# A change to a kernel

A Trainium2 kernel in raw Bass. Each change is traced through the code before it is run; then its result is given, and at the end why.

## The inputs

From the reference program:

~~~python
kernel_name = 'mk_audio_tower_d1_tok_audfeat512_r4_81dd2d'
~~~

The reference program's inputs, by name, type and shape:

~~~text
x: float32 [32, 125, 24]
L0_tok_W: float32 [128, 120]
L0_tok_b: float32 [128]
L0_tok_gamma: float32 [128]
L0_tok_beta: float32 [128]
L0_attn_Wq: float32 [128, 128]
L0_attn_bq: float32 [128]
L0_attn_Wk: float32 [128, 128]
L0_attn_bk: float32 [128]
L0_attn_Wv: float32 [128, 128]
L0_attn_bv: float32 [128]
L0_attn_Wo: float32 [128, 128]
L0_attn_bo: float32 [128]
L0_ffn_gate_w: float32 [16, 128]
L0_ffn_re_w1: float32 [16, 128, 512]
L0_ffn_re_b1: float32 [16, 512]
L0_ffn_re_w2: float32 [16, 512, 128]
L0_ffn_re_b2: float32 [16, 128]
L0_ffn_se_w1: float32 [2, 128, 512]
L0_ffn_se_b1: float32 [2, 512]
L0_ffn_se_w2: float32 [2, 512, 128]
L0_ffn_se_b2: float32 [2, 128]
~~~

## The kernel

This version passes the check below. Parts that the changes do not touch are left out, as marked.

~~~python
from contextlib import ExitStack
import concourse.bass as bass
from concourse import mybir
P = 128
F32 = mybir.dt.float32
ALU = mybir.AluOpType
ACT = mybir.ActivationFunctionType
AX = mybir.AxisListType
COLUMNS = [("tok_b", 1), ("tok_gamma", 1), ("tok_beta", 1), ("bk", 2), ("b1", 8), ("bv", 1)]
WIDE = [("wk", 256), ("wqv", 256), ("wo", 128), ("gate", 16), ("ident", 128), ("head_of", 16),
        ("before", 128), ("every", 128), ("before_e", 256), ("bq", 128), ("numbers", 136), ("item_no", 128),
        ("spare_no", 136), ("difference", 128)]
# ... lines 13 to 23 left out
def build(nc, xT, tok_w, columns, wide, rows, re_w1, re_w2, se_w1, se_w2, re_b2, se_b2, re_b1, out):
    D, B, T = xT.shape
    CTX = tok_w.shape[0] // D
    S = T - CTX + 1
    C = tok_w.shape[1]
    H, DH = 8, 16
    HP = 2 * DH
    G = H * HP // P
    E, _, F = re_w1.shape
# ... lines 33 to 35 left out
    K = 4
    CB = 4
    NCH = B // CB
    QR = P // CB
    CW = CB * S
    N = B * S
    TS = P
# ... lines 43 to 53 left out
    with ExitStack() as ctx:
        def sb(name, shape):
            return ctx.enter_context(nc.sbuf_tensor(name, shape, F32))
        def sem(name):
            return ctx.enter_context(nc.semaphore(name))
# ... lines 59 to 65 left out
        xt_all = sb("xt_all", [P, B, S])
        store = sb("store", [P, B * C])
        hid_t = store[:, 0:B * S].rearrange("p (b s) -> p b s", b=B)
        x2_all = store[0:S, :].rearrange("p (b c) -> p b c", b=B)
        y_all = sb("y_all", [S, B, C])
# ... lines 71 to 74 left out
        st_all = sb("st_all", [S, B, 6])
        mean1 = sb("mean1", [S, B])
        mean2 = sb("mean2", [S, B])
        half_gap = sb("half_gap", [S, B])
        std1 = sb("std1", [S, B])
        rstd1 = sb("rstd1", [S, B])
        std2 = sb("std2", [S, B])
        rstd2 = sb("rstd2", [S, B])
        shift2 = sb("shift2", [S, B])
# ... lines 84 to 108 left out
        BE = B * E
        pick = w_flat[0:S, 0:K * BE].rearrange("s (k b e) -> s k b e", k=K, b=B)
        logits, left, hit = (w_flat[0:S, (K + n) * BE:(K + n + 1) * BE].rearrange("s (b e) -> s b e", b=B)
# ... lines 112 to 114 left out
        chosen = h_flat[0:S, 0:BE].rearrange("s (b e) -> s b e", b=B)
        counts, upto = (h_flat[0:S, n * BE:(n + 1) * BE].rearrange("s (e b) -> s e b", e=E) for n in (1, 2))
        top = sb("top", [S, B, 8])
        place = ctx.enter_context(nc.sbuf_tensor("place", [S, B, 8], mybir.dt.uint32))
        expert_k = sb("expert_k", [S, K, B])
# ... lines 120 to 122 left out
        gate_v = sb("gate_v", [S, K, B])
# ... lines 124 to 148 left out
        shared = x2_all
        back = w_flat[0:S, 0:8 * K * C].rearrange("s (n b k c) -> s n b k c", n=4, b=2, k=K)
        tokens = nc.dram_tensor("tokens", [N, C], F32, kind="Internal").ap()
        results = nc.dram_tensor("results", [1 + K * N + NT * TS, C], F32, kind="Internal").ap()
        ident = wide_sb[:, wide_at["ident"][0]:wide_at["ident"][1]]
        ident_s = ident[0:S, 0:S]
# ... lines 155 to 157 left out
        gate_w = wide_sb[:, wide_at["gate"][0]:wide_at["gate"][1]]
        head_of = wide_sb[:, wide_at["head_of"][0]:wide_at["head_of"][1]].rearrange("p (g h) -> p g h", g=G)
        before = wide_sb[0:S, wide_at["before"][0]:wide_at["before"][0] + S]
        every = wide_sb[0:S, wide_at["every"][0]:wide_at["every"][0] + S]
        before_e = wide_sb[0:S, wide_at["before_e"][0]:wide_at["before_e"][1]].rearrange("p (e f) -> p e f", e=E)
        numbers = wide_sb[:, wide_at["numbers"][0]:wide_at["numbers"][1]]
# ... lines 164 to 167 left out
        bo = rows_sb[0:1, row_at["bo"][0]:row_at["bo"][1]]
        ones = rows_sb[0:1, row_at["ones"][0]:row_at["ones"][0] + S]
        def column(name, n=0):
# ... lines 171 to 176 stand in the diff
        tokw_in = sem("tokw_in")
        params_in = sem("params_in")
        w_in = sem("w_in")
# ... lines 180 to 192 left out
        var1 = sem("var1")
        std1_ok = sem("std1_ok")
        rstd1_ok = sem("rstd1_ok")
        ln_step = sem("ln_step")
        ln_sum = sem("ln_sum")
        h2_kept = sem("h2_kept")
# ... lines 199 to 231 left out
        h2_mv = sem("h2_mv")
        var2 = sem("var2")
        std2_ok = sem("std2_ok")
        rstd2_ok = sem("rstd2_ok")
        x2_sb = sem("x2_sb")
        shift_ok = sem("shift_ok")
        x2_act = sem("x2_act")
        x2t_psum = sem("x2t_psum")
        x2t_sb = sem("x2t_sb")
        lg_psum = sem("lg_psum")
        lg_sb = sem("lg_sb")
        top_sb = sem("top_sb")
        place_sb = sem("place_sb")
        expert_sb = sem("expert_sb")
        pick_sb = sem("pick_sb")
# ... lines 247 to 249 left out
        gstep = sem("gstep")
        diff_sb = sem("diff_sb")
        g_diff = sem("g_diff")
# ... lines 253 to 260 left out
        chosen_ok = sem("chosen_ok")
# ... lines 262 to 281 left out
        part = sem("part")
# ... lines 283 to 288 left out
        def after(eng, s, n, most=B, per=1):
            n = count(n, most)
            if n is not None:
                eng.wait_ge(s, n * per if per != 1 else n)
# ... lines 293 to 336 left out
        def _(sp):
            steps = xT.rearrange("d b t -> d (b t)")
# ... lines 339 to 354 left out
            with sp.Fori(0, NCH) as c:
                sp.wait_ge(x2_sb, c * 2 + 2)
                sp.wait_ge(x2_act, c * 2 + 2)
                sp.dma_start(tokens.rearrange("(b s) c -> s b c", s=S)[:, bass.ts(c, CB), :],
                             x2_all[:, bass.ts(c, CB), :]).then_inc(tokens_out, 16)
# ... lines 360 to 374 left out
            with sp.Fori(0, NCH) as c:
                sp.wait_ge(y_done, c + 1)
                sp.dma_start(out.rearrange("b t c -> t b c")[:, bass.ts(c, CB), :],
                             y_all[:, bass.ts(c, CB), :]).then_inc(stored, 16)
            sp.wait_ge(stored, 16 * NCH)
        W_ALL = 16 * (E // 4 * (1 + FB) + 3)
        @block.gpsimd
        def _(pool):
# ... lines 383 to 389 left out
            def residual(b, p):
# ... lines 391 to 394 left out
                if lives(b - 5):
                    pool.wait_ge(h2_sb, b - 4)
                    nc.gpsimd.tensor_copy(y_all[:, b - 5, :], h2[:, 1 - p, :]).then_inc(h2_kept, 1)
# ... lines 398 to 400 left out
            for k in range(K):
                nc.gpsimd.tensor_tensor(pick[:, k, :, :], pick[:, k, :, :],
                                        gate_v[:, k, :].unsqueeze(2).broadcast_to([S, B, E]),
                                        ALU.mult).then_inc(weighed, 1)
            pool.wait_ge(weighed, 2)
            nc.gpsimd.tensor_tensor(comb[:, :, 0:E], pick[:, 0, :, :], pick[:, 1, :, :], ALU.add).then_inc(comb_ok, 1)
            for k in range(2, K):
                pool.wait_ge(weighed, k + 1)
                pool.wait_ge(comb_ok, k - 1)
                nc.gpsimd.tensor_tensor(comb[:, :, 0:E], comb[:, :, 0:E], pick[:, k, :, :],
                                        ALU.add).then_inc(comb_ok, 1)
            pool.wait_ge(tokens_out, 16 * NCH)
# ... lines 413 to 431 left out
        def _(pe):
            pe.wait_ge(tokw_in, 32)
            windows = frames.rearrange("p (b t) -> p b t", b=B)
            def tok_chunk(c, p):
                after(pe, tok_sb, c - 1, NCH)
                nc.tensor.matmul(ps[:, p, 0:CW], tokw_sb[:, :], windows[:, c * CB:(c + 1) * CB, 0:S],
                                 start=True, stop=True).then_inc(tok_psum, 1)
            for c in range(NCH):
                if c % (NCH // 2) == 0:
                    pe.wait_ge(frames_in[c // (NCH // 2)], 16 * CTX)
                tok_chunk(c, c % 2)
            pe.wait_ge(params_in, 32)
            for c in range(NCH):
                pe.wait_ge(yt_sb, c + 1)
                after(pe, y_sb, c - 1)
                for s in range(CB):
                    mm = nc.tensor.transpose(ps[0:S, 2 + c % 2, s * C:(s + 1) * C],
                                             yt[:, c % 2, s * S:(s + 1) * S], ident)
                mm.then_inc(y_psum, 1)
            nc.tensor.matmul(ps[0:1, M1, 0:C], column("bv"), wo, start=True, stop=False)
            nc.tensor.matmul(ps[0:1, M1, 0:C], ones[0:1, 0:1], bo, start=False, stop=True).then_inc(bo_psum, 1)
# ... lines 453 to 458 stand in the diff
                    for s, n, per in ((x_t_sb, x, 1), (k_sb, k, G), (q_t_sb, q, 1), (o_t_sb, o, 1)):
                        if n is not None:
                            after(pe, s, n, per=per)
# ... lines 462 to 465 left out
                def scores(half):
# ... lines 467 to 472 left out
                    for j in (2 * half, 2 * half + 1):
                        for g in range(G):
                            rows_j = slice(HP * j, HP * j + HP)
                            mm = nc.tensor.matmul(ps[0:S, j, g * S:(g + 1) * S], q_t[rows_j, (r + 1) % 2, g, :],
                                                  k_t[rows_j, (r + 1) % 4, g, :], start=True, stop=True)
                    mm.then_inc(s_psum, 1)
                def turn_prob(half):
# ... lines 480 to 485 left out
                    for n in range(4):
                        mm = nc.tensor.transpose(ps[0:S, 4 + half, n * S:(n + 1) * S],
                                                 prob[:, r % 2, half, n, :], ident_s)
                    mm.then_inc(p_t_psum, 1)
                def outputs(g):
# ... lines 491 to 495 left out
                    mm = nc.tensor.matmul(ps[:, 4 + g, 0:4 * S],
                                          v_pad[:, r, 4 * g:4 * g + 4, :].rearrange("s h d -> s (h d)"),
                                          probs[:, g, :, :], start=True, stop=True)
                    if g == G - 1:
                        mm.then_inc(pv_psum, 1)
                scores(0)
                if lives(i + 2):
                    b = i + 2
                    after(pe, k_sb, b + 1, per=G)
                    m1_free(*((None, None, None, b - 3) if steady else (b, b, b - 3, b - 3)))
                    nc.tensor.matmul(ps[0:S, M1, 0:2 * C], xlnt[:, r % 2, :], wqv,
                                     start=True, stop=True).then_inc(qv_psum, 1)
                    for g in range(G):
                        mm = nc.tensor.matmul(ps[0:S, M1, 2 * C:2 * C + H], k_t[:, (r + 2) % 4, g, :],
                                              head_of[:, g, :], start=(g == 0), stop=(g == G - 1))
                    mm.then_inc(ks_psum, 1)
                turn_prob(0)
                if lives(i + 3):
                    b = i + 3
                    pe.wait_ge(x_ln, b + 1)
                    m0_free(*((None, None, None, b - 4) if steady else (b, b, b - 1, b - 4)))
                    nc.tensor.transpose(ps[:, M0, 0:S], xln[:, (r + 3) % 2, :], ident_s).then_inc(x_t_psum, 1)
                scores(1)
                turn_prob(1)
                if lives(i - 1):
                    b = i - 1
                    pe.wait_ge(o_low, b + 1)
                    pe.wait_ge(o_high, b + 1)
                    m1_free(*((b + 4, b + 4, None, None) if steady else (b + 4, b + 4, b, b)))
# ... lines 525 to 530 stand in the diff
                    m0_free(*((None, None, None, None) if steady else (None, b, b - 1, b - 4)))
                    for g in range(G):
                        mm = nc.tensor.matmul(ps[:, M0, g * S:(g + 1) * S], wk[:, g, :], xlnt[:, (r + 3) % 2, :],
                                              start=True, stop=True)
                    mm.then_inc(k_psum, 1)
                outputs(0)
                if lives(i + 2):
                    b = i + 2
                    pe.wait_ge(q_scaled, b + 1)
                    m0_free(*((None, b + 2, None, None) if steady else (b + 2, b + 2, b, b - 3)))
                    for g in range(G):
                        mm = nc.tensor.transpose(ps[:, M0, g * S:(g + 1) * S],
                                                 qpad[:, r % 2, g * 4:(g + 1) * 4, :].rearrange("s h d -> s (h d)"),
                                                 ident_s)
                    mm.then_inc(q_t_psum, 1)
                if lives(i - 1):
                    b = i - 1
                    pe.wait_ge(o_sb, b + 1)
                    m0_free(*((None, None, None, None) if steady else (b + 5, b + 5, b + 3, b)))
# ... lines 550 to 555 stand in the diff
                    pe.wait_ge(o_t_sb, b + 1)
                    m1_free(*((None, None, None, None) if steady else (b + 4, b + 4, b + 1, b)))
                    nc.tensor.matmul(ps[0:S, M1, 0:C], o_t[:, (r + 3) % 2, :], wo,
                                     start=True, stop=True).then_inc(pr_psum, 1)
            slots(pe, slot)
            def up(c, e, fb):
                after(pe, f1_sb, c * (SH * FB) + (e * FB + fb - FB + 1), 10 ** 6)
                nc.tensor.matmul(ps[:, fb, 0:CW], w1_sb[:, e, fb * P:(fb + 1) * P],
                                 xt_all[:, bass.ts(c, CB), :], start=True, stop=True).then_inc(f1_psum, 1)
            def down(c, of):
                for s in of:
                    for e in range(SH):
# ... lines 568 to 571 left out
                        for fb in range(FB):
                            mm = nc.tensor.matmul(ps[0:S, 4, s * C:(s + 1) * C], act_t[:, e, fb, s * S:(s + 1) * S],
                                                  w2_sb[:, e, fb, :], start=(e == 0 and fb == 0),
                                                  stop=(e == SH - 1 and fb == FB - 1))
                if of[-1] == CB - 1:
                    mm.then_inc(f2_psum, 1)
            def chunk(c, between=None):
                for e in range(SH):
                    for fb in range(FB):
                        up(c, e, fb)
# ... lines 582 to 603 stand in the diff
                flat = chosen[:, :, :].rearrange("s b e -> s (b e)")
                nc.tensor.matmul(ps[0:S, 7, 0:B * E], every, flat, start=True, stop=True).then_inc(ranks_psum, 1)
                nc.tensor.matmul(ps[0:S, 6, 0:B * E], before, flat, start=True, stop=True).then_inc(ranks_psum, 1)
# ... lines 607 to 614 left out
            def item_step(n, p):
                pe.wait_ge(sign_sb, n + 1)
                pe.wait_ge(hot_sb, n + 1)
                start = isinstance(n, int) and n == 0
                stop = isinstance(n, int) and n == K * B - 1
# ... lines 620 to 627 left out
            def slot(i, r):
# ... lines 629 to 633 left out
                if has(i + 1):
# ... lines 635 to 640 left out
                    for fb in range(FB):
                        mm = nc.tensor.matmul(ps[:, 2 + q % 2, fb * TS:(fb + 1) * TS], w_t[:, q % 4, fb * P:(fb + 1) * P],
                                              xg_t[:, q % 4, :], start=True, stop=True)
                    mm.then_inc(up_psum, 1)
                if has(i):
                    pe.wait_ge(up_sb, i + 1)
                    after(pe, yg_sb, i - 1, NT)
                    for fb in range(FB):
                        at = F + FB + fb * C
                        mm = nc.tensor.matmul(ps[:, 4 + r % 2, 0:C], hg_t[:, r % 4, fb, :], w_t[:, r % 4, at:at + C],
                                              start=(fb == 0), stop=(fb == FB - 1))
                    mm.then_inc(down_psum, 1)
            slots_of_tiles(pe, slot)
            pe.wait_ge(yg_sb, NT)
            def turn_weights(m):
                pe.wait_ge(cb_sb, m + 1)
                after(pe, cbt_sb, m, 10 ** 6)
                for p in range(2):
                    mm = nc.tensor.transpose(ps[:, 5, p * S:(p + 1) * S],
                                             comb_b[:, p, :, :].rearrange("s b e -> s (b e)"), ident_s)
                mm.then_inc(cbt_psum, 1)
# ... lines 662 to 678 left out
        def _(act):
# ... lines 680 to 683 left out
            for c in range(NCH):
                act.wait_ge(tok_psum, c + 1)
                nc.scalar.activation(hid_t[:, c * CB:(c + 1) * CB, :].rearrange("p b s -> p (b s)"),
                                     ps[:, c % 2, 0:CW], ACT.Relu, bias=column("tok_b")).then_inc(tok_sb, 1)
            act.wait_ge(bn_var, 1)
            nc.scalar.activation(bn_t[:, 1:2], bn_t[:, 0:1], ACT.Sqrt).then_inc(bn_std, 1)
            act.wait_ge(bn_step, 5)
            for c in range(NCH + 1):
                if c < NCH:
                    after(act, y_psum, c - 1)
                    nc.scalar.activation(yt[:, c % 2, :], hid_t[:, c * CB:(c + 1) * CB, :].rearrange("p b s -> p (b s)"),
                                         ACT.Identity, scale=bn_t[:, 2:3], bias=bn_t[:, 3:4]).then_inc(yt_sb, 1)
                if c > 0:
                    act.wait_ge(y_psum, c)
                    nc.scalar.copy(y_all[:, (c - 1) * CB:c * CB, :].rearrange("s b c -> s (b c)"),
                                   ps[0:S, 3 - c % 2, 0:CB * C]).then_inc(y_sb, 1)
            act.wait_ge(var1, 1)
            nc.scalar.activation(std1[:, :], rstd1[:, :], ACT.Sqrt).then_inc(std1_ok, 1)
            act.wait_ge(params_in, 32)
            act.wait_ge(bo_psum, 1)
# ... lines 704 to 710 stand in the diff
                        act.wait_ge(s_sub, 2 * b + half + 1)
                        x = prob[:, (r + 1) % 2, half, :, :]
                        nc.scalar.activation(x, x, ACT.Exp).then_inc(s_exp, 1)
                def keep_prob_t(half):
                    b = i
                    if lives(b):
                        act.wait_ge(p_t_psum, 2 * b + half + 1)
                        after(act, pv_psum, b - 1)
                        nc.scalar.copy(prob_t[:, r % 2, half, :, :].rearrange("s n t -> s (n t)"),
                                       ps[0:S, 4 + half, 0:4 * S]).then_inc(p_t_sb, 1)
                keep_prob_t(0)
                if lives(i + 3):
# ... lines 723 to 725 left out
                    nc.scalar.copy(xlnt[:, (r + 3) % 2, :], ps[:, M0, 0:S]).then_inc(x_t_sb, 1)
                exp(0)
                keep_prob_t(1)
                if lives(i + 3):
# ... lines 730 to 732 left out
                    for g in range(G):
                        nc.scalar.activation(k_t[:, (r + 3) % 4, g, :], ps[:, M0, g * S:(g + 1) * S], ACT.Relu,
                                             bias=column("bk", g)).then_inc(k_sb, 1)
                if lives(i + 2):
                    b = i + 2
                    act.wait_ge(q_t_psum, b + 1)
                    after(act, o_t_psum, b - 2)
# ... lines 740 to 751 stand in the diff
                    after(act, o_psum, b - 1)
                    for j in LOW:
                        rows_j = slice(HP * j, HP * j + HP)
# ... lines 755 to 776 stand in the diff
            def exp_picked():
                act.wait_ge(g_diff, NCH + 1)
                nc.scalar.activation(gate_v[:, :, :], gate_v[:, :, :], ACT.Exp).then_inc(g_exp, 1)
            def mean(c):
                act.wait_ge(f2_psum, c + 1)
                nc.scalar.activation(shared[:, bass.ts(c, CB), :].rearrange("s b c -> s (b c)"),
                                     ps[0:S, 4, 0:CB * C], ACT.Copy, scale=1.0 / SH).then_inc(shared_sb, 1)
            def chunk(c):
# ... lines 785 to 788 left out
                mean(c)
            act.wait_ge(tokens_out, 16 * NCH)
# ... lines 791 to 793 left out
            mean(0)
            for n in range(FB):
                gelu(1, 0, n)
            def item_step(n, p):
                act.wait_ge(rows_ok, 1)
                after(act, items_psum, n - 3, K * B)
                nc.scalar.activation(row_sign[:, p, :], numbers[0:S, 0:TS], ACT.Sign,
                                     bias=row_bias[:, bass.ds(n, 1)]).then_inc(sign_sb, 1)
# ... lines 802 to 805 left out
            def slot(i, r):
                if has(i + 1):
# ... lines 808 to 810 left out
                    for fb in range(FB):
                        g = nc.scalar.activation(hg_t[:, q % 4, fb, :], ps[:, 2 + q % 2, fb * TS:(fb + 1) * TS], ACT.Gelu,
                                                 bias=w_t[:, q % 4, F + fb:F + fb + 1])
                    g.then_inc(up_sb, 1)
            slots_of_tiles(act, slot)
            def last_chunk(m):
                act.wait_ge(cbt_psum, m + 1)
                after(act, b2_psum, 2 * m, 10 ** 6)
                nc.scalar.copy(comb_t[:, :, :].rearrange("p n s -> p (n s)"), ps[:, 5, 0:2 * S]).then_inc(cbt_sb, 1)
                chunk(m + PRE)
            last_chunk(0)
            with act.Fori(1, NCH // 2) as m:
                last_chunk(m)
            for c in range(PRE + NCH // 2, NCH):
                chunk(c)
        @block.vector
        def _(dve):
            v = nc.vector
            dve.wait_ge(tokw_in, 32)
            for c in range(NCH):
# ... lines 831 to 833 left out
            dve.wait_ge(tok_stats, NCH)
# ... lines 835 to 837 left out
            v.tensor_scalar(bn_t[:, 0:1], bn_mv[:, 1:2], BN_EPS, None, ALU.add).then_inc(bn_var, 1)
            dve.wait_ge(bn_std, 1)
            v.reciprocal(bn_t[:, 2:3], bn_t[:, 1:2]).then_inc(bn_step, 1)
            dve.wait_ge(bn_step, 2)
            v.tensor_tensor(bn_t[:, 2:3], bn_t[:, 2:3], column("tok_gamma"), ALU.mult).then_inc(bn_step, 1)
            dve.wait_ge(bn_step, 3)
            v.scalar_tensor_tensor(bn_t[:, 3:4], bn_mv[:, 0:1], bn_t[:, 2:3], column("tok_beta"),
# ... lines 845 to 873 stand in the diff
                    scores = ps[0:S, 2 * half:2 * half + 2, 0:G * S].rearrange("s j (g t) -> s j g t", g=G)
                    return scores, smax[:, (r + 1) % 2, half, :].rearrange("s (j g) -> s j g", g=G)
                def find_max(half):
                    if scored:
                        dve.wait_ge(s_psum, 2 * (i + 1) + half + 1)
                        scores, top4 = row_max(half)
                        v.tensor_reduce(top4, scores, AX.X, ALU.max).then_inc(s_max, 1)
                def below_max(half):
                    if scored:
# ... lines 883 to 885 left out
                        v.tensor_tensor(x[:, half, :, :, :], scores,
                                        top4.unsqueeze(3).broadcast_to([S, 2, G, S]), ALU.subtract).then_inc(s_sub, 1)
                find_max(0)
                below_max(0)
                if summed:
# ... lines 891 to 893 left out
                    v.tensor_scalar(kden[:, r % 2, :], ps[0:S, M1, 2 * C:2 * C + H], ATT_EPS, None,
                                    ALU.add).then_inc(ks_read, 1)
                    after(dve, q_scaled, b - 1)
                    v.tensor_tensor(q_sb[:, r % 2, :, :].rearrange("s h d -> s (h d)"), ps[0:S, M1, 0:C], bq,
                                    ALU.add).then_inc(qv_sb, 1)
                    dve.wait_ge(ks_read, b + 1)
                    v.reciprocal(krec[:, r % 2, :], kden[:, r % 2, :]).then_inc(ks_rec, 1)
# ... lines 901 to 906 left out
                    v.scalar_tensor_tensor(qpad[:, r % 2, :, 0:DH], q_sb[:, r % 2, :, :], 0.0,
                                           krec[:, r % 2, :].unsqueeze(2).broadcast_to([S, H, DH]),
                                           ALU.max, ALU.mult).then_inc(q_scaled, 1)
                find_max(1)
                if normed:
# ... lines 912 to 914 left out
                    v.reciprocal(orec[:, (r + 3) % 2, :], o[:, :, DH]).then_inc(o_rec, 1)
                    dve.wait_ge(o_rec, b + 1)
                    after(dve, o_t_psum, b - 1)
# ... lines 918 to 923 stand in the diff
                    after(dve, x_t_psum, b - 1)
                    v.tensor_scalar(xln[:, r % 2, :], y_all[:, b, :], mean1[:, bass.ds(b, 1)],
                                    rstd1[:, bass.ds(b, 1)], ALU.subtract, ALU.mult).then_inc(x_ln, 1)
                if lives(i):
# ... lines 928 to 930 left out
                    for j in HIGH:
                        rows_j = slice(HP * j, HP * j + HP)
                        cp = v.tensor_copy(o_pad[rows_j, r % 2, :, :], ps[rows_j, 4:6, j * S:(j + 1) * S])
                    cp.then_inc(o_high, 1)
                if normed:
# ... lines 936 to 938 left out
                    after(dve, h2_kept, b - 1)
                    v.tensor_tensor(h2[:, (r + 3) % 2, :], ps[0:S, M1, 0:C], y_all[:, b, :],
                                    ALU.add).then_inc(h2_sb, 1)
                    dve.wait_ge(h2_sb, b + 1)
# ... lines 943 to 1010 stand in the diff
            then(v.reciprocal(zrec[:, :], zsum[:, :]))
            then(v.tensor_tensor(gate_v[:, :, :], gate_v[:, :, :], zrec[:, :].unsqueeze(1).broadcast_to(over_picked),
                                 ALU.mult))
            then(v.tensor_copy(first[:, :], gate_v[:, 0, :]))
            v.tensor_tensor(gate_v[:, :, :], gate_v[:, :, :], first[:, :].unsqueeze(1).broadcast_to(over_picked),
                            ALU.subtract).then_inc(g_diff, 1)
# ... lines 1017 to 1019 left out
            then(v.tensor_copy(counts[:, :, :], cnt))
            flat = counts[:, :, :].rearrange("s e b -> s (e b)")
            then(v.tensor_tensor_scan(upto[:, :, :].rearrange("s e b -> s (e b)"), flat, flat, 0.0, ALU.add, ALU.max))
            then(v.tensor_copy(total[:, 0:1], upto[:, 0, B - 1:B]))
            then(v.tensor_tensor(total[:, 1:E], upto[:, 1:E, B - 1], upto[:, 0:E - 1, B - 1], ALU.subtract))
            then(v.tensor_scalar(tiles_of[:, :], total[:, :], 1.0 / TS, (TS - 1) / (2.0 * TS), ALU.mult, ALU.add))
            then(v.tensor_scalar(tiles_of[:, :], tiles_of[:, :], MAGIC, None, ALU.add))
            then(v.tensor_scalar(tiles_of[:, :], tiles_of[:, :], MAGIC, None, ALU.subtract))
            then(v.tensor_tensor(tile_pairs[:, :, :], before_e, tiles_of[:, :].unsqueeze(1).broadcast_to([S, E, E]),
                                 ALU.mult))
            then(v.tensor_reduce(tile_at[:, :], tile_pairs[:, :, :], AX.X, ALU.add))
            then(v.tensor_tensor(tile_end[:, :], tile_at[:, :], tiles_of[:, :], ALU.add))
            then(v.tensor_scalar(slot_at[:, :], tile_at[:, :], float(TS), None, ALU.mult))
            then(v.tensor_tensor(slot_at[:, 1:E], slot_at[:, 1:E], upto[:, 0:E - 1, B - 1], ALU.subtract))
            then(v.tensor_tensor(upto[:, :, :], upto[:, :, :], rank_in, ALU.add))
            then(v.tensor_tensor(upto[:, :, :], upto[:, :, :],
                                 slot_at[:, :].unsqueeze(2).broadcast_to([S, E, B]), ALU.add))
            for k in range(K):
# ... lines 1038 to 1046 left out
            v.tensor_scalar(slot_row[:, :, :], slot_row[:, :, :], 0.5, None, ALU.add).then_inc(rows_ok, 1)
# ... lines 1048 to 1050 left out
            v.tensor_tensor(gate_v[:, :, :], gate_v[:, :, :], zrec[:, :].unsqueeze(1).broadcast_to(over_picked),
                            ALU.mult).then_inc(gates_ok, 1)
            tile_at_n = slot_tile[:, :, :].rearrange("s k b -> s (k b)")
            def item_step(n, p):
                after(dve, items_psum, n - 3, K * B)
                v.tensor_scalar(tile_hot[:, p, :], numbers[0:S, 0:NT], tile_at_n[:, bass.ds(n, 1)],
                                item_no[:, bass.ds(n, 1)], ALU.is_equal, ALU.mult).then_inc(hot_sb, 1)
            items(dve, item_step)
            dve.wait_ge(items_psum, K * B)
# ... lines 1060 to 1075 left out
            dve.wait_ge(comb_ok, K - 1)
# ... lines 1077 to 1092 left out
            def combine(b, r, half):
                for k in range(K):
                    ins = v.scalar_tensor_tensor(y_all[:, b, :], back[:, r, half, k, :], gate_v[:, k, bass.ds(b, 1)],
                                                 y_all[:, b, :], ALU.mult, ALU.add)
                    if k < K - 1:
                        ins.then_inc(part, 1)
                        dve.wait_ge(part, b * (K - 1) + (k + 1))
                    else:
                        ins.then_inc(routed_added, 1)
# ... lines 1102 to 1106 left out
            def part_of_tail(m, last):
# ... lines 1108 to 1114 left out
                for p in range(2):
                    dve.wait_ge(b2_psum, 2 * m + p + 1)
                    seqs = y_all[:, bass.ds(8 * m + CB * p, CB), :].rearrange("s b c -> s (b c)")
                    v.tensor_tensor(seqs, ps[0:S, 6 + p, 0:CB * C], seqs, ALU.add).then_inc(b2_added, 1)
                for p in range(2):
# ... lines 1120 to 1122 left out
                    v.tensor_tensor(y_all[:, seqs, :], y_all[:, seqs, :], shared[:, seqs, :],
                                    ALU.add).then_inc(y_done, 1)
# ... lines 1125 to 1129 left out
def kernel(**inputs):
# ... lines 1131 to 1135 left out
    H, DH = 8, 16
    C = a["L0_tok_W"].shape[0]
    E, _, F = a["L0_ffn_re_w1"].shape
    B, T, D = a["x"].shape
# ... lines 1140 to 1144 left out
    S, K = T - a["L0_tok_W"].shape[1] // D + 1, 4
# ... lines 1146 to 1178 left out
~~~

## The check

Each version is built for the chip and then run in the instruction-level simulator with its race detector on. The run must end, and the outputs must be finite and agree with the reference within bounds. A version can fail by a data race, a semaphore race, a deadlock, NaN or inf, wrong values, a read of memory that it has not written, or a refusal by the build. The simulator fills memory that was never written with NaN and refuses most reads of bytes that still belong to an earlier tile.

## Change 1, to the kernel above

~~~diff
--- before.py
+++ after.py
@@ -171,6 +171,7 @@
             at = col_at[name][0] + n
             return cols_sb[:, at:at + 1]
         ps = ctx.enter_context(nc.psum_tensor("ps", [P, 8, 512], F32))
+        PARTS = (slice(0, B - CB), slice(B - CB, B))
         M0, M1 = 6, 7
         LOW, HIGH = (0, 1, 2), (3,)
         frames_in = [sem("frames_in0"), sem("frames_in1")]
@@ -453,6 +454,21 @@
             pe.wait_ge(bo_sb, 1)
             nc.tensor.matmul(ps[0:S, M1, 0:C], ones, bo_v[:, :], start=True, stop=True).then_inc(bo_psum, 1)
             pe.wait_ge(bo_sb, 2)
+            def gate(c):
+                if c < NCH:
+                    pe.wait_ge(x2_sb, (c + 1) * 2)
+                    pe.wait_ge(x2_act, (c + 1) * 2)
+                    after(pe, x2t_sb, c - 1)
+                    for s in range(CB):
+                        mm = nc.tensor.transpose(ps[:, c % 2, s * S:(s + 1) * S], x2_all[:, c * CB + s, :], ident_s)
+                    mm.then_inc(x2t_psum, 1)
+                if c > 0:
+                    pe.wait_ge(x2t_sb, c)
+                    after(pe, lg_sb, c - 2)
+                    for s in range(CB):
+                        mm = nc.tensor.matmul(ps[0:S, 3 - c % 2, s * E:(s + 1) * E], xt_all[:, (c - 1) * CB + s, :],
+                                              gate_w, start=True, stop=True)
+                    mm.then_inc(lg_psum, 1)
             def slot(i, r):
                 steady = not isinstance(i, int)
                 def m0_free(x, k, q, o):
@@ -525,6 +541,8 @@
                     for g in range(G):
                         mm = nc.tensor.transpose(ps[0:S, M1, g * P:(g + 1) * P], o_pad[:, (r + 3) % 2, g, :], ident)
                     mm.then_inc(o_psum, 1)
+                if not steady and i == B:
+                    gate(0)
                 if lives(i + 3):
                     b = i + 3
                     pe.wait_ge(x_t_sb, b + 1)
@@ -550,6 +568,8 @@
                     nc.tensor.transpose(ps[:, M0, G * S:(G + 1) * S],
                                         onorm[:, (r + 3) % 2, :, :].rearrange("s h d -> s (h d)"),
                                         ident_s).then_inc(o_t_psum, 1)
+                if not steady and i == B:
+                    gate(1)
                 outputs(1)
                 if lives(i - 1):
                     b = i - 1
@@ -582,22 +602,8 @@
                 if between is not None:
                     between()
                 down(c, range(CB))
-            for c in range(NCH + 1):
-                if c < NCH:
-                    pe.wait_ge(x2_sb, (c + 1) * 2)
-                    pe.wait_ge(x2_act, (c + 1) * 2)
-                    after(pe, x2t_sb, c - 1)
-                    for s in range(CB):
-                        mm = nc.tensor.transpose(ps[:, 6 + c % 2, s * S:(s + 1) * S], x2_all[:, c * CB + s, :],
-                                                 ident_s)
-                    mm.then_inc(x2t_psum, 1)
-                if c > 0:
-                    pe.wait_ge(x2t_sb, c)
-                    after(pe, lg_sb, c - 2)
-                    for s in range(CB):
-                        mm = nc.tensor.matmul(ps[0:S, 5 - c % 2, s * E:(s + 1) * E], xt_all[:, (c - 1) * CB + s, :],
-                                              gate_w, start=True, stop=True)
-                    mm.then_inc(lg_psum, 1)
+            for c in range(2, NCH + 1):
+                gate(c)
             pe.wait_ge(lg_sb, NCH)
             def ranks():
                 pe.wait_ge(chosen_ok, NCH)
@@ -704,7 +710,21 @@
             nc.scalar.copy(bo_v[:, :], ps[0:1, M1, 0:C]).then_inc(bo_sb, 1)
             act.wait_ge(bo_psum, 2)
             nc.scalar.copy(bo_all[:, :], ps[0:S, M1, 0:C]).then_inc(bo_sb, 1)
+            def deviation(part):
+                act.wait_ge(var2, part + 1)
+                nc.scalar.activation(std2[:, PARTS[part]], rstd2[:, PARTS[part]], ACT.Sqrt).then_inc(std2_ok, 1)
+            def gate(c):
+                if c < NCH:
+                    act.wait_ge(shift_ok, 2 if c == NCH - 1 else 1)
+                    for b in range(c * CB + 2, (c + 1) * CB):
+                        nc.scalar.activation(x2_all[:, b, :], y_all[:, b, :], ACT.Identity, scale=rstd2[:, b:b + 1],
+                                             bias=shift2[:, b:b + 1]).then_inc(x2_act, 1)
+                if c > 0:
+                    act.wait_ge(x2t_psum, c)
+                    nc.scalar.copy(xt_all[:, (c - 1) * CB:c * CB, :].rearrange("p b s -> p (b s)"),
+                                   ps[:, 1 - c % 2, 0:CW]).then_inc(x2t_sb, 1)
             def slot(i, r):
+                last = isinstance(i, int) and i >= B - 1
                 def exp(half):
                     b = i + 1
                     if lives(b):
@@ -740,12 +760,18 @@
                     after(act, s_psum, 2 * b - 2, 2 * B)
                     nc.scalar.copy(q_t[:, r % 2, :, :].rearrange("p g s -> p (g s)"),
                                    ps[:, M0, 0:G * S]).then_inc(q_t_sb, 1)
+                if last and i == B:
+                    gate(0)
                 if lives(i - 1):
                     b = i - 1
                     act.wait_ge(o_t_psum, b + 1)
                     after(act, pr_psum, b - 1)
                     nc.scalar.copy(o_t[:, (r + 3) % 2, :], ps[:, M0, G * S:(G + 1) * S]).then_inc(o_t_sb, 1)
                 exp(1)
+                if last and i == B - 1:
+                    deviation(0)
+                if last and i == B:
+                    gate(1)
                 if lives(i):
                     b = i
                     act.wait_ge(pv_psum, b + 1)
@@ -755,22 +781,15 @@
                         cp = nc.scalar.copy(o_pad[rows_j, r % 2, :, :], ps[rows_j, 4:6, j * S:(j + 1) * S])
                     cp.then_inc(o_low, 1)
             slots(act, slot)
+            gate(2)
+            gate(3)
+            deviation(1)
+            for c in range(4, NCH + 1):
+                gate(c)
             def gelu(c, e, fb):
                 act.wait_ge(f1_psum, c * (SH * FB) + (e * FB + fb + 1))
                 nc.scalar.activation(act_t[:, e, fb, :], ps[:, fb, 0:CW], ACT.Gelu,
                                      bias=column("b1", e * FB + fb)).then_inc(f1_sb, 1)
-            act.wait_ge(var2, 1)
-            nc.scalar.activation(std2[:, :], rstd2[:, :], ACT.Sqrt).then_inc(std2_ok, 1)
-            act.wait_ge(shift_ok, 1)
-            for c in range(NCH + 1):
-                if c < NCH:
-                    for b in range(c * CB + 2, (c + 1) * CB):
-                        nc.scalar.activation(x2_all[:, b, :], y_all[:, b, :], ACT.Identity, scale=rstd2[:, b:b + 1],
-                                             bias=shift2[:, b:b + 1]).then_inc(x2_act, 1)
-                if c > 0:
-                    act.wait_ge(x2t_psum, c)
-                    nc.scalar.copy(xt_all[:, (c - 1) * CB:c * CB, :].rearrange("p b s -> p (b s)"),
-                                   ps[:, 7 - c % 2, 0:CW]).then_inc(x2t_sb, 1)
             act.wait_ge(g_diff, NCH)
             nc.scalar.activation(left[:, :, :], left[:, :, :], ACT.Exp).then_inc(g_exp, 1)
             nc.scalar.activation(gate_v[:, :, :], gate_v[:, :, :], ACT.Exp).then_inc(g_exp, 1)
@@ -845,29 +864,99 @@
                                    ALU.mult, ALU.subtract).then_inc(bn_step, 1)
             dve.wait_ge(bn_step, 4)
             v.tensor_scalar(bn_t[:, 3:4], bn_t[:, 3:4], -1.0, None, ALU.mult).then_inc(bn_step, 1)
-            def join_stats(mean, var, done, ready):
-                v.tensor_tensor(mean[:, :], st_all[:, :, 1], st_all[:, :, 4], ALU.add).then_inc(ln_step, 1)
-                v.tensor_tensor(half_gap[:, :], st_all[:, :, 1], st_all[:, :, 4], ALU.subtract).then_inc(ln_step, 1)
+            def join_stats(mean, var, of, done, ready):
+                v.tensor_tensor(mean[:, of], st_all[:, of, 1], st_all[:, of, 4], ALU.add).then_inc(ln_step, 1)
+                v.tensor_tensor(half_gap[:, of], st_all[:, of, 1], st_all[:, of, 4], ALU.subtract).then_inc(ln_step, 1)
                 dve.wait_ge(ln_step, done + 2)
-                v.tensor_scalar(mean[:, :], mean[:, :], 0.5, None, ALU.mult).then_inc(ln_step, 1)
-                v.scalar_tensor_tensor(half_gap[:, :], half_gap[:, :], 0.25 * C, half_gap[:, :],
+                v.tensor_scalar(mean[:, of], mean[:, of], 0.5, None, ALU.mult).then_inc(ln_step, 1)
+                v.scalar_tensor_tensor(half_gap[:, of], half_gap[:, of], 0.25 * C, half_gap[:, of],
                                        ALU.mult, ALU.mult).then_inc(ln_step, 1)
                 dve.wait_ge(ln_step, done + 4)
-                v.tensor_tensor(var[:, :], st_all[:, :, 2], st_all[:, :, 5], ALU.add).then_inc(ln_sum, 1)
+                v.tensor_tensor(var[:, of], st_all[:, of, 2], st_all[:, of, 5], ALU.add).then_inc(ln_sum, 1)
                 dve.wait_ge(ln_sum, done // 2 + 1)
-                v.tensor_tensor(var[:, :], var[:, :], half_gap[:, :], ALU.add).then_inc(ln_sum, 1)
+                v.tensor_tensor(var[:, of], var[:, of], half_gap[:, of], ALU.add).then_inc(ln_sum, 1)
                 dve.wait_ge(ln_sum, done // 2 + 2)
-                v.tensor_scalar(var[:, :], var[:, :], 1.0 / C, LN_EPS, ALU.mult, ALU.add).then_inc(ready, 1)
+                v.tensor_scalar(var[:, of], var[:, of], 1.0 / C, LN_EPS, ALU.mult, ALU.add).then_inc(ready, 1)
             for b in range(B):
                 dve.wait_ge(y_sb, b // CB + 1)
                 v.bn_stats(st_all[:, b, :], y_all[:, b, :]).then_inc(y_stats, 1)
             dve.wait_ge(y_stats, B)
-            join_stats(mean1, rstd1, 0, var1)
+            join_stats(mean1, rstd1, slice(0, B), 0, var1)
             dve.wait_ge(std1_ok, 1)
             v.reciprocal(rstd1[:, :], std1[:, :]).then_inc(rstd1_ok, 1)
             dve.wait_ge(rstd1_ok, 1)
             dve.wait_ge(pads_zero, 5)
+            steps = [0]
+            def then(ins):
+                steps[0] += 1
+                ins.then_inc(gstep, 1)
+                dve.wait_ge(gstep, steps[0])
+            def sequences(c):
+                return slice(c * CB, (c + 1) * CB)
+            def variance(part):
+                done = PARTS[part].stop
+                dve.wait_ge(h2_mv, done)
+                join_stats(mean2, rstd2, PARTS[part], 4 + 4 * part, var2)
+            def scale(part):
+                of = PARTS[part]
+                dve.wait_ge(std2_ok, part + 1)
+                v.reciprocal(rstd2[:, of], std2[:, of]).then_inc(rstd2_ok, 1)
+                dve.wait_ge(rstd2_ok, part + 1)
+                v.scalar_tensor_tensor(shift2[:, of], mean2[:, of], -1.0, rstd2[:, of], ALU.mult, ALU.mult)\
+                 .then_inc(shift_ok, 1)
+                dve.wait_ge(h2_kept, of.stop)
+            def gate(c):
+                x, lg, pk = c, c - 3, c - 4
+                def normalise(of):
+                    dve.wait_ge(shift_ok, 2 if x == NCH - 1 else 1)
+                    for b in of:
+                        v.tensor_scalar(x2_all[:, b, :], y_all[:, b, :], mean2[:, b:b + 1], rstd2[:, b:b + 1],
+                                        ALU.subtract, ALU.mult).then_inc(x2_sb, 1)
+                if 0 <= lg < NCH:
+                    dve.wait_ge(lg_psum, lg + 1)
+                    v.tensor_copy(logits[:, sequences(lg), :].rearrange("s b e -> s (b e)"),
+                                  ps[0:S, 2 + lg % 2, 0:CB * E]).then_inc(lg_sb, 1)
+                if 0 <= pk < NCH:
+                    dve.wait_ge(place_sb, CB * (pk + 1))
+                    v.tensor_copy(expert_k[:, :, sequences(pk)],
+                                  place[:, sequences(pk), 0:K].rearrange("s b k -> s k b")).then_inc(expert_sb, 1)
+                if x < NCH:
+                    normalise(range(x * CB, x * CB + 1))
+                if 0 <= lg < NCH:
+                    dve.wait_ge(lg_sb, lg + 1)
+                    for b in range(lg * CB, (lg + 1) * CB):
+                        v.max(out=top[:, b, :], in_=logits[:, b, :]).then_inc(top_sb, 1)
+                if 0 <= pk < NCH:
+                    dve.wait_ge(expert_sb, pk + 1)
+                    v.tensor_tensor(pick[:, :, sequences(pk), :],
+                                    expert_k[:, :, sequences(pk)].unsqueeze(3).broadcast_to([S, K, CB, E]),
+                                    numbers[0:S, 0:E].unsqueeze(1).unsqueeze(1).broadcast_to([S, K, CB, E]),
+                                    ALU.is_equal).then_inc(pick_sb, 1)
+                if x < NCH:
+                    normalise(range(x * CB + 1, x * CB + 2))
+                if 0 <= lg < NCH:
+                    for b in range(lg * CB, (lg + 1) * CB):
+                        dve.wait_ge(top_sb, b + 1)
+                        v.max_index(out=place[:, b, :], in_max=top[:, b, :], in_values=logits[:, b, :])\
+                         .then_inc(place_sb, 1)
+                if 0 <= pk < NCH:
+                    dve.wait_ge(pick_sb, pk + 1)
+                    v.tensor_reduce(chosen[:, sequences(pk), :],
+                                    pick[:, :, sequences(pk), :].rearrange("s k b e -> s b e k"),
+                                    AX.X, ALU.add).then_inc(chosen_ok, 1)
+                if 0 <= lg < NCH:
+                    v.tensor_tensor(left[:, sequences(lg), :], logits[:, sequences(lg), :],
+                                    top[:, sequences(lg), 0:1].broadcast_to([S, CB, E]), ALU.subtract)\
+                     .then_inc(diff_sb, 1)
+                    v.tensor_tensor(gate_v[:, :, sequences(lg)],
+                                    top[:, sequences(lg), 0:K].rearrange("s b k -> s k b"),
+                                    top[:, sequences(lg), 0:1].rearrange("s b k -> s k b")
+                                    .broadcast_to([S, K, CB]), ALU.subtract).then_inc(g_diff, 1)
             def slot(i, r):
+                last = isinstance(i, int) and i == B
+                if last:
+                    scale(0)
+                    gate(0)
                 scored, summed, normed = lives(i + 1), lives(i + 2), lives(i - 1)
                 x = prob[:, (r + 1) % 2, :, :, :].rearrange("s h (j g) t -> s h j g t", g=G)
                 def row_max(half):
@@ -918,6 +1007,8 @@
                     v.tensor_tensor(onorm[:, (r + 3) % 2, :, :], o[:, :, 0:DH],
                                     orec[:, (r + 3) % 2, :].unsqueeze(2).broadcast_to([S, H, DH]),
                                     ALU.mult).then_inc(o_sb, 1)
+                if last:
+                    gate(1)
                 below_max(1)
                 if lives(i + 4):
                     b = i + 4
@@ -943,68 +1034,16 @@
                     v.bn_stats(ln_st[:, (r + 3) % 2, :], h2[:, (r + 3) % 2, :]).then_inc(h2_st, 1)
                     dve.wait_ge(h2_st, b + 1)
                     v.tensor_copy(st_all[:, b, :], ln_st[:, (r + 3) % 2, :]).then_inc(h2_mv, 1)
+                if isinstance(i, int) and i == B - 2:
+                    variance(0)
             slots(dve, slot)
-            dve.wait_ge(h2_mv, B)
-            dve.wait_ge(h2_kept, B)
-            join_stats(mean2, rstd2, 4, var2)
-            dve.wait_ge(std2_ok, 1)
-            v.reciprocal(rstd2[:, :], std2[:, :]).then_inc(rstd2_ok, 1)
-            dve.wait_ge(rstd2_ok, 1)
-            steps = [0]
-            def then(ins):
-                steps[0] += 1
-                ins.then_inc(gstep, 1)
-                dve.wait_ge(gstep, steps[0])
-            def sequences(c):
-                return slice(c * CB, (c + 1) * CB)
-            v.scalar_tensor_tensor(shift2[:, :], mean2[:, :], -1.0, rstd2[:, :], ALU.mult, ALU.mult)\
-             .then_inc(shift_ok, 1)
-            for c in range(NCH + 4):
-                x, lg, pk = c, c - 3, c - 4
-                def normalise(of):
-                    for b in of:
-                        v.tensor_scalar(x2_all[:, b, :], y_all[:, b, :], mean2[:, b:b + 1], rstd2[:, b:b + 1],
-                                        ALU.subtract, ALU.mult).then_inc(x2_sb, 1)
-                if 0 <= lg < NCH:
-                    dve.wait_ge(lg_psum, lg + 1)
-                    v.tensor_copy(logits[:, sequences(lg), :].rearrange("s b e -> s (b e)"),
-                                  ps[0:S, 4 + lg % 2, 0:CB * E]).then_inc(lg_sb, 1)
-                if 0 <= pk < NCH:
-                    dve.wait_ge(place_sb, CB * (pk + 1))
-                    v.tensor_copy(expert_k[:, :, sequences(pk)],
-                                  place[:, sequences(pk), 0:K].rearrange("s b k -> s k b")).then_inc(expert_sb, 1)
-                if x < NCH:
-                    normalise(range(x * CB, x * CB + 1))
-                if 0 <= lg < NCH:
-                    dve.wait_ge(lg_sb, lg + 1)
-                    for b in range(lg * CB, (lg + 1) * CB):
-                        v.max(out=top[:, b, :], in_=logits[:, b, :]).then_inc(top_sb, 1)
-                if 0 <= pk < NCH:
-                    dve.wait_ge(expert_sb, pk + 1)
-                    v.tensor_tensor(pick[:, :, sequences(pk), :],
-                                    expert_k[:, :, sequences(pk)].unsqueeze(3).broadcast_to([S, K, CB, E]),
-                                    numbers[0:S, 0:E].unsqueeze(1).unsqueeze(1).broadcast_to([S, K, CB, E]),
-                                    ALU.is_equal).then_inc(pick_sb, 1)
-                if x < NCH:
-                    normalise(range(x * CB + 1, x * CB + 2))
-                if 0 <= lg < NCH:
-                    for b in range(lg * CB, (lg + 1) * CB):
-                        dve.wait_ge(top_sb, b + 1)
-                        v.max_index(out=place[:, b, :], in_max=top[:, b, :], in_values=logits[:, b, :])\
-                         .then_inc(place_sb, 1)
-                if 0 <= pk < NCH:
-                    dve.wait_ge(pick_sb, pk + 1)
-                    v.tensor_reduce(chosen[:, sequences(pk), :],
-                                    pick[:, :, sequences(pk), :].rearrange("s k b e -> s b e k"),
-                                    AX.X, ALU.add).then_inc(chosen_ok, 1)
-                if 0 <= lg < NCH:
-                    v.tensor_tensor(left[:, sequences(lg), :], logits[:, sequences(lg), :],
-                                    top[:, sequences(lg), 0:1].broadcast_to([S, CB, E]), ALU.subtract)\
-                     .then_inc(diff_sb, 1)
-                    v.tensor_tensor(gate_v[:, :, sequences(lg)],
-                                    top[:, sequences(lg), 0:K].rearrange("s b k -> s k b"),
-                                    top[:, sequences(lg), 0:1].rearrange("s b k -> s k b")
-                                    .broadcast_to([S, K, CB]), ALU.subtract).then_inc(g_diff, 1)
+            gate(2)
+            variance(1)
+            gate(3)
+            gate(4)
+            scale(1)
+            for c in range(5, NCH + 4):
+                gate(c)
             over_picked = [S, K, B]
             dve.wait_ge(g_exp, 2)
             then(v.tensor_reduce(zsum[:, :], left[:, :, :], AX.X, ALU.add))
~~~

### Trace

1. Hunks in order.
 - `PARTS` is added.
 - PE: `gate(c)` is defined before `slot`. Transposes go to bank `c % 2` and logits to bank `3 - c % 2`. `gate(0)` and `gate(1)` run inside slot `i == B`. The old loop becomes `range(2, NCH + 1)`; banks 6/7 and 4/5 become 0/1 and 2/3.
 - ScalarE: `deviation(part)` and `gate(c)` are added. `deviation(0)` sits in slot B-1, gates 0 and 1 in slot B, then gate 2, gate 3, `deviation(1)`, gates 4 to 8. The old block goes.
 - VectorE: `join_stats` takes a slice. `variance`, `scale` and `gate` are new. `variance(0)` ends slot B-2; `scale(0)`, gate 0 and gate 1 sit in slot B; then gate 2, `variance(1)`, gate 3, gate 4, `scale(1)`, gates 5 to 11. The wait `h2_kept >= B` moves from before the statistics to after `shift_ok`.

2. Sizes. `before_e` is 256 wide and reshaped to E by E, so E = 16. `item_no` is 128 wide and is indexed by `K * B` items, so B = 32 and NCH = 8. `wo` is 128 wide, so C = 128. `PARTS` is (0..28, 28..32). The bodies of `slots`, `lives` and `count` are left out. The `lives(i + 4)` branch changes its answer at i = 28, and `isinstance(i, int)` tests exist already, so slots 28 to 32 being peeled with integer i fits the printed code.

3. Do the statistics counts agree? `join_stats` adds 4 to `ln_step`, 2 to `ln_sum` and 1 to `ready`. The first call has done 0 and waits for 2, 4 and 1, 2. `variance(0)` has done 4: 6, 8 and 3, 4. `variance(1)` has done 8: 10, 12 and 5, 6. These are the running totals. `var2` reaches 1 then 2, `deviation` waits `part + 1`, and `std2_ok`, `rstd2_ok` and `shift_ok` follow the same way. Every increment of each comes from one engine.

4. Are the statistics of part 0 complete? In slot 30 `normed` handles b = 29, so `h2_mv` reaches 30 and the wait is for 28. Part 1 waits for 32 after slot 32. The copies still in flight at the first call touch columns of `st_all` outside 0..27. `half_gap`, `mean2`, `rstd2` and `std2` are used on disjoint slices. The reciprocal overwrites `rstd2[:, of]` only after `std2_ok`, so the ScalarE read of that variance is over.

5. The moved `h2_kept` wait. Pool writes `y_all[:, b - 5, :]` and increments `h2_kept`. ScalarE's `gate` reads `y_all` after `shift_ok` alone, and `scale` signals `shift_ok` before `dve.wait_ge(h2_kept, of.stop)`. Can ScalarE read a sequence Pool has not written?
 For part 0: in slot 31 VectorE meets `after(dve, h2_kept, b - 1)` with b = 30, thus 29. `shift_ok` = 1 comes later on that queue, so sequences 0..28 are kept, and gates 0 to 6 read at most 27.

6. For part 1: in slot 32 the same line waits only for 30, so sequences 30 and 31 are uncovered when `shift_ok` becomes 2. ScalarE `gate(7)` reads exactly 30 and 31 after `act.wait_ge(shift_ok, 2 ...)`. Another chain has to order this.
 ScalarE `gate(6)` precedes it and waits `x2t_psum >= 6`. That sixth increment is PE `gate(5)`, which first waits `x2_sb >= 12`. The eleventh and twelfth `x2_sb` increments are VectorE `gate(5)`, which the loop `range(5, NCH + 4)` places after `scale(1)` and so after `h2_kept >= 32`. The chain Pool, VectorE, PE, ScalarE orders the read. VectorE's own reads of 28 and 29 are in `gate(7)`, after the same wait.

7. Does slot 32 deadlock?
 - ScalarE `deviation(0)` in slot 31 needs the end of VectorE slot 30, which needs `pr_psum` 30 from PE slot 30: earlier work.
 - VectorE starts slot 32 with `scale(0)`, needing `std2_ok` 1 and `h2_kept` 28; step 5 has both. `x2_sb` = 2.
 - ScalarE `gate(0)` gives `x2_act` = 2.
 - PE transposes `o_pad` (`o_psum`) first, then `gate(0)` gives `x2t_psum` = 1.
 - VectorE makes `onorm` (`o_sb` 32), then `gate(1)`: `x2_sb` = 4.
 - PE waits `o_sb`, gives `o_t_psum` and enters `gate(1)`. ScalarE copies `o_t`, runs `gate(1)`: `x2_act` = 4, then waits `x2t_psum` 1 and gives `x2t_sb` 1. PE finishes chunk 0 logits, `lg_psum` 1, then the `pr` matmul.
 - VectorE waits for that only after its `gate(1)`. No cycle.

8. After the slots. PE `gate(2)` needs `x2_sb` 6 (VectorE `gate(2)`) and `x2_act` 6 (ScalarE `gate(2)`). ScalarE `gate(3)` needs `x2t_psum` 3, from PE `gate(2)`. Then `deviation(1)` needs `var2` 2, issued before VectorE `gate(3)`. VectorE `gate(3)` needs `lg_psum` 1, `gate(4)` needs 2, which PE `gate(2)` gives from `x2t_sb` 2. `scale(1)` needs `std2_ok` 2, available. A middle trip: VectorE `gate(5)` needs `lg_psum` 3 from PE `gate(3)`, which needs `x2_sb` 8 and `x2t_sb` 3, both earlier. Last: PE `gate(8)` needs `x2t_sb` 8 and `lg_sb` 6; VectorE `gate(8)` gives `lg_sb` 6 after `lg_psum` 6. It drains through `gate(11)`.

9. PSUM banks on entry. Scores of b = 31 used banks 0..3 in slot 30. VectorE's subtraction ends before `s_sub`, and PE's `x2_sb` wait follows VectorE's slot 32, so those reads are finished. In slot 32 the attention uses only `M0` and `M1`; probabilities and outputs for b = 32 do not live, as the printed ScalarE copies guard. The PSUM page makes a bank conflict of simultaneous access by two engines to one bank and quadrant. The parities must hold: chunk 0 is written in bank 0 and copied from `1 - 1 % 2` = 0; its logits go to bank `3 - 1` = 2 and are read at `2 + 0`. Chunk 1: bank 1, logits bank 3. Reuse waits are `x2t_sb >= c - 1` and `lg_sb >= c - 2`, which cover chunk c-2 and chunk c-3, the former owners.

10. Banks on exit. `up` writes banks `fb`, starting at 0, now freshly used by the gate. PE `gate(8)` waits `x2t_sb` 8 and the kept `pe.wait_ge(lg_sb, NCH)` covers banks 2 and 3. Ranks write 6 and 7 after `chosen_ok`, behind VectorE's read of `pr`; `o_t_sb` covered `M0`.

11. SBUF lifetimes. `x2_all` shares `store` with `hid_t`, whose last ScalarE reads lie in the token stage. `xt_all` is its own tensor. What else `store`, `w_flat` and `h_flat` might hold stands in omitted lines; of these the moved gate work writes only `store` during a slot, and the copies into `logits` still start after slot 32. Names: `part` as a parameter shadows the semaphore only inside `variance`, `scale` and `deviation`; `combine` still sees the semaphore. `steps`, `then` and `sequences` merely move up.

12. Operands and same-engine reads. The sliced operands are SBUF views of the former tensors. `normalise` waits `shift_ok`, so its `[P,1]` scalars are complete, which the Vector engine page demands for a scalar operand just written. The SP token store keeps both waits, `x2_sb` and `x2_act`.

13. Weighing: no fault was found. The riskiest access is ScalarE's read of `y_all[:, 30:32]` with `shift_ok` ahead of `h2_kept`; `act.wait_ge(x2t_psum, c)` in `gate(6)`, behind VectorE's `gate(5)`, closes it. Residual doubt lies in the unseen aliases of `store` and the peeling in `slots`. The forecast is a pass.

Verdict before the run: it passes the check (chance of passing: 83 in 100).

### Result

The version passed the check.

## Why change 1 passed

A near version read memory that it had not written, or went out of bounds:

~~~text
RuntimeError: Attempt to read data for sbuf tensor mean2 (id: 22) accessed memory that's uninitialized
~~~

From that version to this one:

~~~diff
--- before.py
+++ after.py
@@ -894,6 +894,4 @@
             def sequences(c):
                 return slice(c * CB, (c + 1) * CB)
-            v.scalar_tensor_tensor(shift2[:, :], mean2[:, :], -1.0, rstd2[:, :], ALU.mult, ALU.mult)\
-             .then_inc(shift_ok, 1)
             def variance(part):
                 done = PARTS[part].stop
~~~

The easiest break lies in moving `shift2` from after the whole statistics pass to pieces around the slots. In this version its only writer is `scale(part)`. That runs on the VectorE queue after `variance(part)` and behind `dve.wait_ge(std2_ok, part + 1)`, then `dve.wait_ge(rstd2_ok, part + 1)`, so the `mean2[:, of]` and `rstd2[:, of]` it reads are written: columns 0..27 for part 0, 28..31 for part 1.

The near version differs by one statement, a full-width `v.scalar_tensor_tensor(shift2[:, :], mean2[:, :], -1.0, rstd2[:, :], ALU.mult, ALU.mult)` between `sequences` and `variance`. Those are only function definitions. The statement itself is emitted there, ahead of `slots(dve, slot)`, when `join_stats` has been called only for `mean1` and `rstd1`. The message names `mean2` as uninitialized, which is this operand.

The line would also have raised `shift_ok` to 1 early, releasing ScalarE's `act.wait_ge(shift_ok, ...)` before part 0 was scaled; that consequence was not run. The rule is the check's: a version can fail by a read of memory that it has not written. The order of writer and reader comes from the code.

On a chip. No chip run of this version is shown, and a pass in the simulator leaves that open.

The trace in hindsight. The forecast was right. Steps 3 and 4 matched each part's statistics and counters to their waits; step 6 closed the read of sequences 30 and 31 through VectorE `gate(5)`, PE `gate(5)` and ScalarE `gate(6)`. Step 9 has a false reason: "PE's `x2_sb` wait follows VectorE's slot 32". `x2_sb` reaches 2 in `gate(0)`, at the start of slot 32, so the wait follows slot 31; the slot 30 subtraction is still earlier. Step 7's "step 5 has both" is also wrong: step 5 shows only `h2_kept`, and `std2_ok` 1 comes from `deviation(0)` in slot 31, the bullet before it. Steps 2 and 11 leaned on left-out `slots`, `lives` and buffer aliases; the pass settles both for the simulator's check.

To carry over. When a whole-tensor computation is split into parts and hoisted above a loop among function definitions, check that no full-width statement remains at the new place, and that each part's reader comes after that part's writer.
